# Embedding field interactions of second and third order feeding a three-layer perceptron

A Trainium2 kernel in raw Bass, and a series of changes to it. Each change is traced through the code, then its result is given.

The batch of 512 is handled in four chunks of 128, and five queues are ordered only by explicit semaphores. The gpsimd queue gathers embedding rows. The vector queue transposes them into `emb`, builds pair products in `prod`, and writes the D columns of `blk`; the scalar queue writes the E and F columns. The tensor queue builds and transposes combined weights (`u_y` and `u_m` before the contraction of the first chunk, `v_y` and `v_x` after it). For each chunk it contracts `prod` with `blk` in banks 0 to 3, sums z1 and z2 in banks 4 and 5, and runs the perceptron of the previous chunk in banks 6, 7, 4 and 5. The scalar queue empties every bank into SBUF, and the sync queue loads weights and moves cross terms into `m_x`.

## The inputs

The reference program's inputs, by name, type and shape:

~~~text
dense_ctx: float32 [512, 16]
ids: int32 [512, 26]
tbl_0: float32 [1000, 32]
tbl_1: float32 [125000, 32]
tbl_2: float32 [12500, 32]
tbl_3: float32 [125000, 32]
tbl_4: float32 [1250, 32]
tbl_5: float32 [125000, 32]
tbl_6: float32 [12500, 32]
tbl_7: float32 [1250, 32]
tbl_8: float32 [125000, 32]
tbl_9: float32 [1000, 32]
tbl_10: float32 [125000, 32]
tbl_11: float32 [12500, 32]
tbl_12: float32 [1000, 32]
tbl_13: float32 [125000, 32]
tbl_14: float32 [1250, 32]
tbl_15: float32 [1000, 32]
tbl_16: float32 [125000, 32]
tbl_17: float32 [12500, 32]
tbl_18: float32 [1000, 32]
tbl_19: float32 [12500, 32]
tbl_20: float32 [1000, 32]
tbl_21: float32 [1000, 32]
tbl_22: float32 [1250, 32]
tbl_23: float32 [1000, 32]
tbl_24: float32 [1000, 32]
tbl_25: float32 [1000, 32]
W_top1: float32 [272, 512]
b_top1: float32 [512]
W_top2: float32 [512, 256]
b_top2: float32 [256]
W_top3: float32 [256, 1]
L0_rec_W1: float32 [128, 26, 26]
L0_rec_b1: float32 [128]
L0_rec_W2: float32 [128, 128, 26]
L0_rec_b2: float32 [128]
~~~

## The kernel

This version passes the check below.

~~~python
import concourse.bass as bass
from concourse import mybir
from concourse.alu_op_type import AluOpType as ALU
from contextlib import ExitStack
FIELDS, K, BATCH, HID = 26, 32, 512, 128
CHUNK = 128
CHUNKS = BATCH // CHUNK
QUADS = 4
GROUPS = CHUNK // QUADS
STARTS, SIZES = (0, 10, 18), (10, 8, 8)
D, E, F = 0, 1, 2
PARTS = (E, F, D)
ND, NE, NF = SIZES
TRI = [n * (n + 1) // 2 for n in SIZES]
ROWS_AT = (0, TRI[0], TRI[0] + TRI[1])
ONE = sum(TRI)
NY = ONE + 1
NEF = NE * NF
NX = NEF + NE + NF
CY = FIELDS + 1
CX = ND + 1
PCOLS = NY + NX
CROSS = NEF + ND * (NE + NF)
MROWS = CROSS // 2
DEEP = ND // 2
RCOLS = NY + CROSS
WRAP = tuple(n // 2 - 1 for n in SIZES)
EMB_AT = (0, ND + WRAP[0], ND + NE + WRAP[0] + WRAP[1])
EMB_COLS = FIELDS + sum(WRAP)
YB, XB = 4, 8
U1, U2 = 512, 256
def shift_row(part, s):
    n = SIZES[part]
    return ROWS_AT[part] + (s * n if s <= n // 2 else (n - s) * n + s)
def tower_kernel(nc, dense_t, ids, tables, w_top1, b_top1, w_top2, b_top2, w_top3, w1, b1, w2t, b2, out):
    f32, i32 = mybir.dt.float32, mybir.dt.int32
    ACT = mybir.ActivationFunctionType
    assert NY == 128 and NEF == 64 and NE == NF and CROSS == NE * (ND + NF) + NF * ND and ND % 2 == 0
    with ExitStack() as ctx:
        def sb(name, shape, dt=f32):
            return ctx.enter_context(nc.sbuf_tensor(name, shape, dt))
        def sem(name):
            return ctx.enter_context(nc.semaphore(name))
        def view(t, offset, dims, at=0, parts=128):
            row = 1
            for n in t.shape[1:]:
                row *= n
            return bass.AP(t, at * row + offset, [[row, parts]] + [list(d) for d in dims])
        ids_all = sb("ids_all", [128, CHUNKS, FIELDS], i32)
        rows = sb("rows", [128, FIELDS, K])
        emb = sb("emb", [128, GROUPS, EMB_COLS])
        blk = sb("blk", [128, GROUPS, QUADS, CY])
        prod = sb("prod", [128, GROUPS, PCOLS])
        t_y = sb("t_y", [NY, CY, CHUNK])
        t_x = sb("t_x", [128, 1 + DEEP, CHUNK])
        t_f = sb("t_f", [128, ND, CHUNK])
        w1_raw = sb("w1_raw", [128, FIELDS, FIELDS])
        wq = sb("wq", [128, FIELDS, FIELDS])
        w2 = sb("w2", [128, FIELDS, HID])
        wq_y = sb("wq_y", [128, NY])
        wq_cross = sb("wq_cross", [128, 3, CROSS])
        r = sb("r", [128, FIELDS, RCOLS])
        s_x = sb("s_x", [128, ND, NEF])
        v_y = sb("v_y", [NY, FIELDS, HID])
        v_x = sb("v_x", [2 * NEF, DEEP, HID])
        u_y = sb("u_y", [NY, HID])
        u_m = sb("u_m", [MROWS, 2, HID])
        m_x = sb("m_x", [MROWS, 2, CHUNK])
        ident = sb("ident", [128, 128])
        b2_col = sb("b2_col", [128, 1])
        kb2 = sb("kb2", [128, 1])
        z = sb("z", [128, 2, CHUNK])
        dense = sb("dense", [16, BATCH])
        wt1 = sb("wt1", [128, 2, U1])
        wt1d = sb("wt1d", [16, U1])
        bt1 = sb("bt1", [128, U1 // 128])
        wt2 = sb("wt2", [128, U1 // 128, U2])
        bt2 = sb("bt2", [128, U2 // 128])
        wt3 = sb("wt3", [128, U2 // 128])
        h1 = sb("h1", [128, U1 // 128, CHUNK])
        h2 = sb("h2", [128, U2 // 128, CHUNK])
        y = sb("y", [1, BATCH])
        bank = [ctx.enter_context(nc.psum_tensor(f"bank{n}", [128, 512], f32)) for n in range(8)]
        ps_y, ps_x = bank[0:2], bank[2:4]
        ps_z = bank[4:6]
        ps_h1 = (bank[6], bank[7], bank[4], bank[5])
        ps_h2, ps_out = (bank[6], bank[7]), bank[4]
        ids_loaded, w1_loaded, w2_loaded, b1_loaded = sem("ids_loaded"), sem("w1_loaded"), sem("w2_loaded"), sem("b1_loaded")
        mlp_loaded, b2_loaded = sem("mlp_loaded"), sem("b2_loaded")
        rows_in = [sem(f"rows_in{p}") for p in range(3)]
        rows_used = [sem(f"rows_used{p}") for p in range(3)]
        presets = sem("presets")
        ident_ready = sem("ident_ready")
        dve_done = sem("dve_done")
        wq_ready = sem("wq_ready")
        cross_mm, cross_out = sem("cross_mm"), sem("cross_out")
        cross_added = sem("cross_added")
        turned, turned_out = sem("turned"), sem("turned_out")
        kb2_ready = sem("kb2_ready")
        pairs_ready = sem("pairs_ready")
        blk_copied = sem("blk_copied")
        prod_ready = sem("prod_ready")
        y_mm, x_mm = sem("y_mm"), sem("x_mm")
        y_out, x_out = sem("y_out"), sem("x_out")
        z2_mm, z1_mm, z2_out, z1_out = sem("z2_mm"), sem("z1_mm"), sem("z2_out"), sem("z1_out")
        m_moved = sem("m_moved")
        h1_mm, h1_out, h2_mm, h2_out = sem("h1_mm"), sem("h1_out"), sem("h2_mm"), sem("h2_out")
        out_mm, out_out, stored = sem("out_mm"), sem("out_out"), sem("stored")
        NYB, NXB = GROUPS // YB, GROUPS // XB
        TURN_U = [("uy", 0, 1), ("um", 0, 2)]
        TURN_V = [("vy", n, min(4, FIELDS - n)) for n in range(0, FIELDS, 4)] + [("vx", n, min(4, DEEP - n)) for n in range(0, DEEP, 4)]
        U1T, U2T = U1 // 128, U2 // 128
        M_LOADS = (1 + ND) * 16
        CROSS_BANKS = 6
        TURN_BANKS = (6, 7) + (5, 4, 6, 7, 0, 1, 2, 3, 4)
        GATED = 5
        block = ctx.enter_context(nc.Block())
        @block.sync
        def _(sp):
            sp.dma_start(ids_all[:, :, :], ids.rearrange("(c p) f -> p c f", p=CHUNK)).then_inc(ids_loaded, 16)
            sp.dma_start(w1_raw[:, :, :], w1).then_inc(w1_loaded, 16)
            half = FIELDS // 2
            sp.dma_start(w2[:, 0:half, :], w2t[:, 0:half, :]).then_inc(w2_loaded, 16)
            sp.dma_start(w2[:, half:, :], w2t[:, half:, :]).then_inc(w2_loaded, 16)
            sp.dma_start(wt1[:, :, :], w_top1[0:2 * HID, :].rearrange("(t p) n -> p t n", p=128)).then_inc(mlp_loaded, 16)
            sp.dma_start(wt1d[:, :], w_top1[2 * HID:, :]).then_inc(mlp_loaded, 16)
            sp.dma_start(dense[:, :], dense_t).then_inc(mlp_loaded, 16)
            sp.dma_start(wt2[:, :, :], w_top2.rearrange("(t p) n -> p t n", p=128)).then_inc(mlp_loaded, 16)
            sp.dma_start(bt1[:, :], b_top1).then_inc(mlp_loaded, 16)
            sp.dma_start(bt2[:, :], b_top2).then_inc(mlp_loaded, 16)
            sp.dma_start(wt3[:, :], w_top3).then_inc(mlp_loaded, 16)
            def move_m(c, first):
                sp.wait_ge(x_out, NXB * (c + 1))
                if not first:
                    sp.wait_ge(z1_mm, c)
                sp.dma_start(m_x[0:NEF, 0, :], t_x[NEF:2 * NEF, 0, :]).then_inc(m_moved, 16)
                for j in range(ND):
                    n, row = divmod(NEF + j * (NE + NF), MROWS)
                    sp.dma_start(m_x[row:row + NE + NF, n, :], t_f[NEF:NX, j, :]).then_inc(m_moved, 16)
            move_m(0, True)
            with sp.Fori(1, CHUNKS) as c:
                move_m(c, False)
            sp.wait_ge(out_out, CHUNKS)
            sp.dma_start(out, y[:, :]).then_inc(stored, 16)
            sp.wait_ge(stored, 16)
        MLP_LOADS = 7 * 16
        @block.gpsimd
        def _(pool):
            pool.memset(ident[:, :], 0.0).then_inc(ident_ready, 1)
            pool.wait_ge(ident_ready, 1)
            pool.affine_select(out=ident[:, :], in_=ident[:, :], compare_op=ALU.not_equal, fill=1.0, base=0,
                               pattern=[[-1, 128]], channel_multiplier=1).then_inc(ident_ready, 1)
            pool.wait_ge(ids_loaded, 16)
            for c in range(CHUNKS):
                for p in PARTS:
                    if c > 0:
                        pool.wait_ge(rows_used[p], c)
                    for f in range(STARTS[p], STARTS[p] + SIZES[p]):
                        pool.indirect_dma_start(
                            rows[:, f, :], None, tables[f],
                            bass.IndirectOffsetOnAxis(ap=ids_all[:, c, f:f + 1], axis=0)).then_inc(rows_in[p], 16)
        def diagonal(part, s):
            return view(wq, STARTS[part] * (FIELDS + 1) + s, [(FIELDS + 1, SIZES[part] - s)])
        def blk_views(p, q):
            here = slice(32 * q, 32 * q + 32)
            return (blk[here, :, q, 1 + STARTS[p]:1 + STARTS[p] + SIZES[p]],
                    emb[here, :, EMB_AT[p]:EMB_AT[p] + SIZES[p]])
        @block.vector
        def _(dve):
            steps = [0]
            def settle(instruction):
                steps[0] += 1
                instruction.then_inc(dve_done, 1)
                dve.wait_ge(dve_done, steps[0])
            dve.wait_ge(w1_loaded, 16)
            settle(dve.tensor_tensor(wq[:, :, :], w1_raw[:, :, :], w1_raw[:, :, :].rearrange("p a b -> p b a"), ALU.add))
            settle(dve.tensor_copy(view(wq, 0, [(FIELDS + 1, FIELDS)]), view(w1_raw, 0, [(FIELDS + 1, FIELDS)])))
            d0, e0, f0 = STARTS
            for p in range(3):
                for s in range(SIZES[p]):
                    at = shift_row(p, s)
                    dve.tensor_copy(wq_y[:, at:at + SIZES[p] - s], diagonal(p, s))
            def block_of(out_t, offset, a0, na, c0, nc_):
                step = nc_
                if isinstance(offset, tuple):
                    offset, step = offset
                return dve.tensor_copy(view(out_t, offset, [(step, na), (1, nc_)]), wq[:, a0:a0 + na, c0:c0 + nc_])
            block_of(wq_cross, 0, e0, NE, f0, NF)
            block_of(wq_cross, NEF, d0, ND, e0, NE + NF)
            block_of(wq_cross, (CROSS, ND + NF), e0, NE, d0, ND)
            block_of(wq_cross, (CROSS + ND, ND + NF), e0, NE, f0, NF)
            block_of(wq_cross, CROSS + NE * (ND + NF), f0, NF, d0, ND)
            block_of(wq_cross, 2 * CROSS, f0, NF, d0, ND + NE)
            block_of(wq_cross, 2 * CROSS + NF * (ND + NE), e0, NE, d0, ND).then_inc(wq_ready, 1)
            settle(dve.memset(blk[:, :, :, :], 0.0))
            for q in range(QUADS):
                dve.memset(blk[32 * q:32 * q + 32, :, q, 0:1], 1.0)
            dve.memset(prod[:, :, ONE:ONE + 1], 1.0).then_inc(presets, 1)
            def products(c, first):
                for p in PARTS:
                    at, size = STARTS[p], SIZES[p]
                    dve.wait_ge(rows_in[p], 16 * size * (c + 1))
                    col = EMB_AT[p]
                    if not first:
                        dve.wait_ge(blk_copied, 2 * c)
                    dve.transpose(emb[:, :, col + size:col + size + WRAP[p]].rearrange("p g f -> p f g"),
                                  rows[:, at:at + WRAP[p], :])
                    dve.transpose(emb[:, :, col:col + size].rearrange("p g f -> p f g"),
                                  rows[:, at:at + size, :]).then_inc(rows_used[p], 1)
                    dve.wait_ge(rows_used[p], c + 1)
                    if p == PARTS[0] and not first:
                        dve.wait_ge(x_mm, NXB * c)
                    if p == D:
                        for q in range(QUADS):
                            dve.tensor_copy(*blk_views(p, q))
                    n, rows_at, gs = size, ROWS_AT[p], (EMB_COLS, GROUPS)
                    shifts = (n + 1) // 2
                    last = dve.tensor_tensor(view(prod, rows_at, [(PCOLS, GROUPS), (n, shifts), (1, n)]),
                                             view(emb, col, [gs, (0, shifts), (1, n)]),
                                             view(emb, col, [gs, (1, shifts), (1, n)]), ALU.mult)
                    if n % 2 == 0:
                        last = dve.tensor_tensor(prod[:, :, rows_at + n * shifts:rows_at + n * shifts + n // 2],
                                                 emb[:, :, col:col + n // 2], emb[:, :, col + n // 2:col + n], ALU.mult)
                    if p == F:
                        dve.tensor_tensor(view(prod, NY, [(PCOLS, GROUPS), (NF, NE), (1, NF)]),
                                          view(emb, EMB_AT[E], [gs, (1, NE), (0, NF)]),
                                          view(emb, EMB_AT[F], [gs, (0, NE), (1, NF)]), ALU.mult)
                        last = dve.tensor_copy(view(prod, NY + NEF, [(PCOLS, GROUPS), (NE, 2), (1, NE)]),
                                               view(emb, EMB_AT[E], [gs, (EMB_AT[F] - EMB_AT[E], 2), (1, NE)]))
                        last.then_inc(pairs_ready, 1)
                last.then_inc(prod_ready, 1)
            products(0, True)
            dve.wait_ge(cross_out, FIELDS)
            other, single = NY, NY + NEF
            wide = ND + NE
            def add_cross(which):
                for s in range(which, ND):
                    rows_at = shift_row(D, s)
                    dst = view(r, e0 * RCOLS + rows_at, [(1, ND - s), (RCOLS, NE + NF)])
                    src = single + ((s * RCOLS) if which == 0 else s * (NE + NF))
                    dve.tensor_tensor(dst, dst, view(r, src, [(RCOLS + NE + NF, ND - s), (1, NE + NF)]), ALU.add)
                part_row = ROWS_AT[F] - ROWS_AT[E]
                part_src = NE * RCOLS
                for s in range(which, NE):
                    rows_at, n = shift_row(E, s), NE - s
                    src = e0 * RCOLS + other + ((s * RCOLS) if which == 0 else s * wide)
                    dst = view(r, rows_at, [(part_row, 2), (1, n), (RCOLS, ND)])
                    dve.tensor_tensor(dst, dst, view(r, src, [(part_src, 2), (RCOLS + wide, n), (1, ND)]), ALU.add)
                    dst = view(r, f0 * RCOLS + rows_at, [(part_row - part_src, 2), (1, n), (RCOLS, NE)])
                    dve.tensor_tensor(dst, dst, view(r, src + ND, [(part_src, 2), (RCOLS + wide, n), (1, NE)]), ALU.add)
                dst = view(r, NY, [(NF, NE), (1, NF), (RCOLS, ND)])
                tail = NY + NE * wide
                if which == 0:
                    src = view(r, f0 * RCOLS + tail, [(ND, NE), (RCOLS, NF), (1, ND)])
                else:
                    src = view(r, e0 * RCOLS + tail, [(RCOLS, NE), (ND, NF), (1, ND)])
                sum_t = dst if which == 0 else view(s_x, 0, [(NF, NE), (1, NF), (NEF, ND)])
                return dve.tensor_tensor(sum_t, dst, src, ALU.add)
            settle(add_cross(0))
            add_cross(1).then_inc(cross_added, 1)
            with dve.Fori(1, CHUNKS) as c:
                products(c, False)
        @block.scalar
        def _(act):
            act.dma_start(wq_y[:, ONE:ONE + 1], b1).then_inc(b1_loaded, 16)
            act.dma_start(b2_col[:, :], b2).then_inc(b2_loaded, 16)
            act.wait_ge(b2_loaded, 16)
            act.activation(kb2[:, :], b2_col[:, :], ACT.Copy, scale=float(K)).then_inc(kb2_ready, 1)
            act.wait_ge(kb2_ready, 1)
            def turn_out(turns, first):
                for n, (what, c0, m) in enumerate(turns):
                    dst = {"uy": None, "um": u_m, "vx": v_x, "vy": v_y}[what]
                    src = bank[TURN_BANKS[first + n]]
                    act.wait_ge(turned, first + n + 1)
                    if what == "uy":
                        ins = act.activation(u_y[:, :], src[0:NY, 0:HID], ACT.Copy)
                    else:
                        ins = act.activation(dst[:, c0:c0 + m, :].rearrange("p c h -> p (c h)"),
                                             src[0:dst.shape[0], 0:m * HID], ACT.Copy)
                    ins.then_inc(turned_out, 1)
            def blk_copy(c, first):
                for p in (E, F):
                    act.wait_ge(rows_used[p], c + 1)
                    if not first:
                        act.wait_ge(x_mm, NXB * c)
                    for q in range(QUADS):
                        ins = act.activation(*blk_views(p, q), ACT.Copy)
                    ins.then_inc(blk_copied, 1)
            def t_out(c, between=None):
                for n in range(NYB):
                    if between:
                        between(c - 1, n)
                    act.wait_ge(y_mm, NYB * c + n + 1)
                    act.activation(
                        view(t_y, n * YB, [(32, QUADS), (CHUNK, CY), (1, YB)], parts=NY),
                        view(ps_y[n % 2], 0, [(CY, QUADS), (1, CY), (QUADS * CY, YB)], parts=NY),
                        ACT.Copy).then_inc(y_out, 1)
                    if n % 2 == 1:
                        m = n // 2
                        act.wait_ge(x_mm, NXB * c + m + 1)
                        for dst, first_slot, first_col, step, cols, at, src_at, parts in (
                                (t_x, 0, 0, 2, 1 + DEEP, NEF, 0, NEF),
                                (t_x, 1, 1, 2, DEEP, 0, 0, NEF),
                                (t_f, 0, 1, 1, ND, NEF, NEF, NE + NF)):
                            ins = act.activation(
                                view(dst, first_slot * CHUNK + m * XB, [(32, QUADS), (CHUNK, cols), (1, XB)], at, parts),
                                view(ps_x[m % 2], first_col, [(CX, QUADS), (step, cols), (QUADS * CX, XB)], src_at, parts),
                                ACT.Copy)
                        ins.then_inc(x_out, 1)
            def z_out(c, which, mm, done, bias):
                act.wait_ge(mm, c + 1)
                if bias is None:
                    act.activation(z[:, which, :], ps_z[which][:, 0:CHUNK], ACT.Copy).then_inc(done, 1)
                else:
                    act.activation(z[:, which, :], ps_z[which][:, 0:CHUNK], ACT.Identity, bias=bias).then_inc(done, 1)
            def relu(c, tiles, mm, done, dst, src, bias):
                for t in range(tiles):
                    act.wait_ge(mm, tiles * c + t + 1)
                    act.activation(dst[:, t, :], src[t][:, 0:CHUNK], ACT.Relu,
                                   bias=bias[:, t:t + 1]).then_inc(done, 1)
            def out_copy(c):
                act.wait_ge(out_mm, c + 1)
                act.activation(y[0:1, bass.ts(c, CHUNK)], ps_out[0:1, 0:CHUNK], ACT.Copy).then_inc(out_out, 1)
            def perceptron(c, step):
                if step == 0:
                    relu(c, U1T, h1_mm, h1_out, h1, ps_h1, bt1)
                    relu(c, U2T, h2_mm, h2_out, h2, ps_h2, bt2)
                if step == 2:
                    out_copy(c)
            for c in range(FIELDS):
                act.wait_ge(cross_mm, c + 1)
                act.activation(r[:, c, :], bank[c % CROSS_BANKS][:, 0:RCOLS], ACT.Copy).then_inc(cross_out, 1)
                if c == FIELDS - GATED - 1:
                    turn_out(TURN_U, 0)
                    act.wait_ge(presets, 1)
                    blk_copy(0, True)
            t_out(0)
            turn_out(TURN_V, len(TURN_U))
            blk_copy(1, False)
            act.wait_ge(mlp_loaded, MLP_LOADS)
            z_out(0, 1, z2_mm, z2_out, kb2[:, 0:1])
            z_out(0, 0, z1_mm, z1_out, None)
            with act.Fori(1, CHUNKS - 1) as c:
                t_out(c, perceptron)
                blk_copy(c + 1, False)
                z_out(c, 1, z2_mm, z2_out, kb2[:, 0:1])
                z_out(c, 0, z1_mm, z1_out, None)
            t_out(CHUNKS - 1, perceptron)
            z_out(CHUNKS - 1, 1, z2_mm, z2_out, kb2[:, 0:1])
            z_out(CHUNKS - 1, 0, z1_mm, z1_out, None)
            for step in range(NYB):
                perceptron(CHUNKS - 1, step)
        @block.tensor
        def _(pe):
            part_of = [p for p in range(3) for _ in range(SIZES[p])]
            pe.wait_ge(wq_ready, 1)
            pe.wait_ge(w2_loaded, 32)
            pe.wait_ge(b1_loaded, 16)
            busy = {4: (turned_out, 2), 6: (y_out, NYB), 8: (x_out, NXB), 10: (turned_out, 4)}
            def turn(turns, first):
                for n, (what, c0, m) in enumerate(turns):
                    at = first + n
                    if at in busy:
                        pe.wait_ge(*busy[at])
                    ps = bank[TURN_BANKS[at]]
                    for j in range(m):
                        if what == "uy":
                            src = wq_y[:, :]
                        elif what == "um":
                            src = wq_cross[:, D, j * MROWS:(j + 1) * MROWS]
                        elif what == "vy":
                            src = r[:, c0 + j, 0:NY]
                        else:
                            src = view(s_x, 2 * (c0 + j) * NEF, [(1, 2 * NEF)])
                        ins = pe.transpose(ps[0:{"um": MROWS}.get(what, 128), j * HID:(j + 1) * HID], src, ident[:, :])
                    ins.then_inc(turned, 1)
            def t_matmuls(c, first, between=None):
                pe.wait_ge(prod_ready, c + 1)
                pe.wait_ge(blk_copied, 2 * (c + 1))
                for n in range(NYB):
                    if between:
                        between(c - 1, n)
                    if not first or n >= 2:
                        pe.wait_ge(y_out, NYB * c + n - 1)
                    for j in range(YB):
                        g = n * YB + j
                        ins = pe.matmul(ps_y[n % 2][0:NY, j * QUADS * CY:(j + 1) * QUADS * CY], prod[:, g, 0:NY],
                                        blk[:, g, :, :].rearrange("p q c -> p (q c)"), start=True, stop=True)
                    ins.then_inc(y_mm, 1)
                    if n % 2 == 1:
                        m = n // 2
                        if not first or m >= 2:
                            pe.wait_ge(x_out, NXB * c + m - 1)
                        for j in range(XB):
                            g = m * XB + j
                            ins = pe.matmul(ps_x[m % 2][0:NX, j * QUADS * CX:(j + 1) * QUADS * CX], prod[:, g, NY:],
                                            blk[:, g, :, 0:CX], start=True, stop=True)
                        ins.then_inc(x_mm, 1)
            def z2_matmuls(c, first):
                pe.wait_ge(y_out, NYB * (c + 1))
                if not first:
                    pe.wait_ge(z2_out, c)
                for j in range(FIELDS):
                    if first and j % 4 == 0:
                        pe.wait_ge(turned_out, len(TURN_U) + j // 4 + 1)
                    pe.matmul(ps_z[1][:, 0:CHUNK], v_y[:, j, :], t_y[:, 1 + j, :], start=(j == 0), stop=False)
                pe.wait_ge(x_out, NXB * (c + 1))
                if first:
                    pe.wait_ge(turned_out, len(TURN_U) + len(TURN_V))
                for j in range(DEEP):
                    ins = pe.matmul(ps_z[1][:, 0:CHUNK], v_x[:, j, :], t_x[:, 1 + j, :], start=False, stop=(j == DEEP - 1))
                ins.then_inc(z2_mm, 1)
            def z1_matmuls(c, first):
                if not first:
                    pe.wait_ge(out_out, c)
                pe.matmul(ps_z[0][:, 0:CHUNK], u_y[:, :], t_y[:, 0, :], start=True, stop=False)
                pe.wait_ge(m_moved, M_LOADS * (c + 1))
                for j in range(2):
                    ins = pe.matmul(ps_z[0][:, 0:CHUNK], u_m[:, j, :], m_x[:, j, :], start=False, stop=(j == 1))
                ins.then_inc(z1_mm, 1)
            def mlp1(c):
                pe.wait_ge(z2_out, c + 1)
                for t in range(U1T):
                    ps = ps_h1[t][:, 0:CHUNK]
                    pe.matmul(ps, wt1d[:, t * 128:(t + 1) * 128], dense[:, bass.ts(c, CHUNK)], start=True, stop=False)
                    pe.matmul(ps, wt1[:, 1, t * 128:(t + 1) * 128], z[:, 1, :], start=False, stop=False)
                    if t == 0:
                        pe.wait_ge(z1_out, c + 1)
                    pe.matmul(ps, wt1[:, 0, t * 128:(t + 1) * 128], z[:, 0, :], start=False, stop=True).then_inc(h1_mm, 1)
            def mlp2(c):
                for t in range(U2T):
                    for k in range(U1T):
                        if t == 0:
                            pe.wait_ge(h1_out, U1T * c + k + 1)
                        ins = pe.matmul(ps_h2[t][:, 0:CHUNK], wt2[:, k, t * 128:(t + 1) * 128],
                                        h1[:, k, :], start=(k == 0), stop=(k == U1T - 1))
                    ins.then_inc(h2_mm, 1)
            def mlp3(c):
                for k in range(U2T):
                    pe.wait_ge(h2_out, U2T * c + k + 1)
                    ins = pe.matmul(ps_out[0:1, 0:CHUNK], wt3[:, k:k + 1], h2[:, k, :], start=(k == 0), stop=(k == U2T - 1))
                ins.then_inc(out_mm, 1)
            def perceptron(c, step):
                if step == 1:
                    mlp3(c)
            for c in range(FIELDS):
                if c == FIELDS - GATED:
                    pe.wait_ge(ident_ready, 2)
                    turn(TURN_U, 0)
                    pe.wait_ge(pairs_ready, 1)
                if c >= CROSS_BANKS:
                    pe.wait_ge(cross_out, c - CROSS_BANKS + 1)
                ps = bank[c % CROSS_BANKS]
                pe.matmul(ps[:, 0:NY], w2[:, c, :], wq_y[:, :], start=True, stop=True)
                pe.matmul(ps[:, NY:RCOLS], w2[:, c, :], wq_cross[:, part_of[c], :], start=True, stop=True).then_inc(cross_mm, 1)
            pe.wait_ge(cross_out, FIELDS)
            t_matmuls(0, True)
            pe.wait_ge(cross_added, 1)
            turn(TURN_V, len(TURN_U))
            pe.wait_ge(mlp_loaded, MLP_LOADS)
            z2_matmuls(0, True)
            z1_matmuls(0, True)
            with pe.Fori(1, CHUNKS) as c:
                pe.wait_ge(pairs_ready, c + 1)
                mlp1(c - 1)
                mlp2(c - 1)
                t_matmuls(c, False, perceptron)
                z2_matmuls(c, False)
                z1_matmuls(c, False)
            mlp1(CHUNKS - 1)
            mlp2(CHUNKS - 1)
            mlp3(CHUNKS - 1)
def kernel(**inputs):
    import numpy as np
    import concourse.bacc as bacc
    from concourse.bass_utils import run_bass_kernel_spmd
    nc = bacc.Bacc("TRN2", target_bir_lowering=False, num_devices=1)
    laid_out = {
        "dense_t": np.ascontiguousarray(np.transpose(inputs["dense_ctx"])),
        "ids": np.ascontiguousarray(inputs["ids"]),
        "w_top1": np.ascontiguousarray(inputs["W_top1"]),
        "b_top1": np.ascontiguousarray(np.transpose(np.reshape(inputs["b_top1"], (4, 128)))),
        "w_top2": np.ascontiguousarray(inputs["W_top2"]),
        "b_top2": np.ascontiguousarray(np.transpose(np.reshape(inputs["b_top2"], (2, 128)))),
        "w_top3": np.ascontiguousarray(np.transpose(np.reshape(inputs["W_top3"], (2, 128)))),
        "w1": np.ascontiguousarray(inputs["L0_rec_W1"]),
        "b1": np.ascontiguousarray(np.reshape(inputs["L0_rec_b1"], (128, 1))),
        "w2t": np.ascontiguousarray(np.transpose(inputs["L0_rec_W2"], (1, 2, 0))),
        "b2": np.ascontiguousarray(np.reshape(inputs["L0_rec_b2"], (128, 1))),
    }
    for f in range(FIELDS):
        laid_out[f"tbl_{f}"] = np.ascontiguousarray(inputs[f"tbl_{f}"])
    dram = {name: nc.dram_tensor(name, a.shape, mybir.dt.from_np(a.dtype), kind="ExternalInput").ap()
            for name, a in laid_out.items()}
    out = nc.dram_tensor("scores", (1, BATCH), mybir.dt.float32, kind="ExternalOutput").ap()
    tower_kernel(nc, dram["dense_t"], dram["ids"], [dram[f"tbl_{f}"] for f in range(FIELDS)],
                 dram["w_top1"], dram["b_top1"], dram["w_top2"], dram["b_top2"], dram["w_top3"],
                 dram["w1"], dram["b1"], dram["w2t"], dram["b2"], out)
    result = run_bass_kernel_spmd(nc, [laid_out], core_ids=[0])
    return np.reshape(result.results[0]["scores"], (BATCH, 1))
~~~

## The check

Each version is built for the chip and then run in the instruction-level simulator with its race detector on. The run must end, and the outputs must be finite and agree with the reference within bounds. A version can fail by a data race (a PSUM bank conflict among them), a semaphore race, a deadlock, NaN or inf, wrong values, a read of memory that it has not written, or a refusal by the build. The simulator fills memory that was never written with NaN and refuses most reads of bytes that still belong to an earlier tile.

## Change 1, to the kernel above

~~~diff
--- before.py
+++ after.py
@@ -209,7 +209,7 @@
                                   rows[:, at:at + size, :]).then_inc(rows_used[p], 1)
                     dve.wait_ge(rows_used[p], c + 1)
                     if p == PARTS[0] and not first:
-                        dve.wait_ge(x_mm, NXB * c)
+                        dve.wait_ge(y_mm, NYB * c)
                     if p == D:
                         for q in range(QUADS):
                             dve.tensor_copy(*blk_views(p, q))
@@ -295,8 +295,8 @@
                         view(t_y, n * YB, [(32, QUADS), (CHUNK, CY), (1, YB)], parts=NY),
                         view(ps_y[n % 2], 0, [(CY, QUADS), (1, CY), (QUADS * CY, YB)], parts=NY),
                         ACT.Copy).then_inc(y_out, 1)
-                    if n % 2 == 1:
-                        m = n // 2
+                    if n < NXB:
+                        m = n
                         act.wait_ge(x_mm, NXB * c + m + 1)
                         for dst, first_slot, first_col, step, cols, at, src_at, parts in (
                                 (t_x, 0, 0, 2, 1 + DEEP, NEF, 0, NEF),
@@ -338,16 +338,16 @@
             turn_out(TURN_V, len(TURN_U))
             blk_copy(1, False)
             act.wait_ge(mlp_loaded, MLP_LOADS)
+            z_out(0, 0, z1_mm, z1_out, None)
             z_out(0, 1, z2_mm, z2_out, kb2[:, 0:1])
-            z_out(0, 0, z1_mm, z1_out, None)
             with act.Fori(1, CHUNKS - 1) as c:
                 t_out(c, perceptron)
                 blk_copy(c + 1, False)
+                z_out(c, 0, z1_mm, z1_out, None)
                 z_out(c, 1, z2_mm, z2_out, kb2[:, 0:1])
-                z_out(c, 0, z1_mm, z1_out, None)
             t_out(CHUNKS - 1, perceptron)
+            z_out(CHUNKS - 1, 0, z1_mm, z1_out, None)
             z_out(CHUNKS - 1, 1, z2_mm, z2_out, kb2[:, 0:1])
-            z_out(CHUNKS - 1, 0, z1_mm, z1_out, None)
             for step in range(NYB):
                 perceptron(CHUNKS - 1, step)
         @block.tensor
@@ -387,8 +387,8 @@
                         ins = pe.matmul(ps_y[n % 2][0:NY, j * QUADS * CY:(j + 1) * QUADS * CY], prod[:, g, 0:NY],
                                         blk[:, g, :, :].rearrange("p q c -> p (q c)"), start=True, stop=True)
                     ins.then_inc(y_mm, 1)
-                    if n % 2 == 1:
-                        m = n // 2
+                    if n < NXB:
+                        m = n
                         if not first or m >= 2:
                             pe.wait_ge(x_out, NXB * c + m - 1)
                         for j in range(XB):
@@ -396,7 +396,7 @@
                             ins = pe.matmul(ps_x[m % 2][0:NX, j * QUADS * CX:(j + 1) * QUADS * CX], prod[:, g, NY:],
                                             blk[:, g, :, 0:CX], start=True, stop=True)
                         ins.then_inc(x_mm, 1)
-            def z2_matmuls(c, first):
+            def z_matmuls(c, first):
                 pe.wait_ge(y_out, NYB * (c + 1))
                 if not first:
                     pe.wait_ge(z2_out, c)
@@ -404,29 +404,31 @@
                     if first and j % 4 == 0:
                         pe.wait_ge(turned_out, len(TURN_U) + j // 4 + 1)
                     pe.matmul(ps_z[1][:, 0:CHUNK], v_y[:, j, :], t_y[:, 1 + j, :], start=(j == 0), stop=False)
-                pe.wait_ge(x_out, NXB * (c + 1))
                 if first:
                     pe.wait_ge(turned_out, len(TURN_U) + len(TURN_V))
-                for j in range(DEEP):
-                    ins = pe.matmul(ps_z[1][:, 0:CHUNK], v_x[:, j, :], t_x[:, 1 + j, :], start=False, stop=(j == DEEP - 1))
-                ins.then_inc(z2_mm, 1)
-            def z1_matmuls(c, first):
-                if not first:
+                else:
                     pe.wait_ge(out_out, c)
                 pe.matmul(ps_z[0][:, 0:CHUNK], u_y[:, :], t_y[:, 0, :], start=True, stop=False)
                 pe.wait_ge(m_moved, M_LOADS * (c + 1))
                 for j in range(2):
                     ins = pe.matmul(ps_z[0][:, 0:CHUNK], u_m[:, j, :], m_x[:, j, :], start=False, stop=(j == 1))
                 ins.then_inc(z1_mm, 1)
+                pe.wait_ge(x_out, NXB * (c + 1))
+                for j in range(DEEP):
+                    ins = pe.matmul(ps_z[1][:, 0:CHUNK], v_x[:, j, :], t_x[:, 1 + j, :], start=False, stop=(j == DEEP - 1))
+                ins.then_inc(z2_mm, 1)
             def mlp1(c):
-                pe.wait_ge(z2_out, c + 1)
-                for t in range(U1T):
-                    ps = ps_h1[t][:, 0:CHUNK]
-                    pe.matmul(ps, wt1d[:, t * 128:(t + 1) * 128], dense[:, bass.ts(c, CHUNK)], start=True, stop=False)
-                    pe.matmul(ps, wt1[:, 1, t * 128:(t + 1) * 128], z[:, 1, :], start=False, stop=False)
-                    if t == 0:
-                        pe.wait_ge(z1_out, c + 1)
-                    pe.matmul(ps, wt1[:, 0, t * 128:(t + 1) * 128], z[:, 0, :], start=False, stop=True).then_inc(h1_mm, 1)
+                pe.wait_ge(z1_out, c + 1)
+                for tiles in (range(2), range(2, U1T)):
+                    for t in tiles:
+                        ps = ps_h1[t][:, 0:CHUNK]
+                        pe.matmul(ps, wt1d[:, t * 128:(t + 1) * 128], dense[:, bass.ts(c, CHUNK)], start=True, stop=False)
+                        pe.matmul(ps, wt1[:, 0, t * 128:(t + 1) * 128], z[:, 0, :], start=False, stop=False)
+                    if tiles[0] == 0:
+                        pe.wait_ge(z2_out, c + 1)
+                    for t in tiles:
+                        pe.matmul(ps_h1[t][:, 0:CHUNK], wt1[:, 1, t * 128:(t + 1) * 128], z[:, 1, :],
+                                  start=False, stop=True).then_inc(h1_mm, 1)
             def mlp2(c):
                 for t in range(U2T):
                     for k in range(U1T):
@@ -458,15 +460,13 @@
             pe.wait_ge(cross_added, 1)
             turn(TURN_V, len(TURN_U))
             pe.wait_ge(mlp_loaded, MLP_LOADS)
-            z2_matmuls(0, True)
-            z1_matmuls(0, True)
+            z_matmuls(0, True)
             with pe.Fori(1, CHUNKS) as c:
                 pe.wait_ge(pairs_ready, c + 1)
                 mlp1(c - 1)
                 mlp2(c - 1)
                 t_matmuls(c, False, perceptron)
-                z2_matmuls(c, False)
-                z1_matmuls(c, False)
+                z_matmuls(c, False)
             mlp1(CHUNKS - 1)
             mlp2(CHUNKS - 1)
             mlp3(CHUNKS - 1)
~~~

The change issues the x matmuls in the first NXB steps, runs z1 before z2's x terms, splits mlp1 in two passes, and has products wait on y_mm. Two things are to be checked: whether blk_copy, still waiting on x_mm, writes blk only after the chunk's last y matmul has read it, and whether mlp1 writes banks 4 and 5 only after both z_out copies have read them.

On the scalar queue `blk_copy(1, False)` follows `t_out(0)`, and in the loop `blk_copy(c + 1, False)` follows `t_out(c, perceptron)`. Step 7 of `t_out` waits for `y_mm` at NYB * c + 8, the last y batch of that chunk, and `blk_copy` itself waits for all four x batches. The vector queue's wait on `y_mm` at NYB * c also covers the x batches, which stand in steps 0 to 3: matmuls complete in program order (the Trainium skill, "TensorE: Matmul & The Clock Gate"). Every reader of `blk` and `prod` is therefore done before a rewrite.

`ps_z` is banks 4 and 5, and `ps_h1` is banks 6, 7, 4, 5. `mlp1` waits for `z1_out`, writes banks 6 and 7, waits for `z2_out`, and only then writes tiles 2 and 3. Both copies have finished by then. The scalar queue copies z1 first and the tensor queue raises `z1_mm` first, so no circle forms. In the first chunk `turned_out` at 2 + 9 = 11 precedes the `u_y` matmul, so bank 4's last turn has been read.

Verdict: it passes the check.

Result: the version passed the check.

## Change 2, on top of change 1

~~~diff
--- before.py
+++ after.py
@@ -282,7 +282,7 @@
                 for p in (E, F):
                     act.wait_ge(rows_used[p], c + 1)
                     if not first:
-                        act.wait_ge(x_mm, NXB * c)
+                        act.wait_ge(y_mm, NYB * c)
                     for q in range(QUADS):
                         ins = act.activation(*blk_views(p, q), ACT.Copy)
                     ins.then_inc(blk_copied, 1)
~~~

The change makes blk_copy wait on y_mm at NYB * c instead of x_mm at NXB * c before it overwrites the E and F columns of blk. Two things are to be checked: whether y_mm at that count implies that every y and x matmul of the earlier chunk has read blk, and whether y_mm can reach that count without any later instruction of the scalar queue.

`t_matmuls` raises `y_mm` once per step, eight times a chunk, so NYB * c is reached by step 7 of chunk c - 1. The x batches carry `if n < NXB:` and stand in steps 0 to 3 of the same queue, before that step. Matmuls complete in program order, so when the last y matmul has finished, all 32 y matmuls and all 32 x matmuls of the chunk have read `blk`. One count therefore covers both kinds of reader.

Step 7 of chunk c - 1 needs `y_out` at NYB * (c - 1) + 6, raised in step 5 of `t_out(c - 1)`. The largest x wait, for m = 3, needs `x_out` at NXB * (c - 1) + 2. Both stand before `blk_copy(c, False)` on the scalar queue. Step 7 of `t_out(c - 1)` has moreover already waited for `y_mm` at exactly NYB * c. The new wait is therefore met when the queue reaches it, and it needs nothing that the scalar queue issues later.

Verdict: it passes the check.

Result: the version passed the check.

## Change 3, on top of change 2

~~~diff
--- before.py
+++ after.py
@@ -90,6 +90,7 @@
         rows_in = [sem(f"rows_in{p}") for p in range(3)]
         rows_used = [sem(f"rows_used{p}") for p in range(3)]
         presets = sem("presets")
+        near = sem("near")
         ident_ready = sem("ident_ready")
         dve_done = sem("dve_done")
         wq_ready = sem("wq_ready")
@@ -113,7 +114,7 @@
         M_LOADS = (1 + ND) * 16
         CROSS_BANKS = 6
         TURN_BANKS = (6, 7) + (5, 4, 6, 7, 0, 1, 2, 3, 4)
-        GATED = 5
+        GATED = 9
         block = ctx.enter_context(nc.Block())
         @block.sync
         def _(sp):
@@ -397,26 +398,29 @@
                                             blk[:, g, :, 0:CX], start=True, stop=True)
                         ins.then_inc(x_mm, 1)
             def z_matmuls(c, first):
-                pe.wait_ge(y_out, NYB * (c + 1))
-                if not first:
-                    pe.wait_ge(z2_out, c)
-                for j in range(FIELDS):
-                    if first and j % 4 == 0:
-                        pe.wait_ge(turned_out, len(TURN_U) + j // 4 + 1)
-                    pe.matmul(ps_z[1][:, 0:CHUNK], v_y[:, j, :], t_y[:, 1 + j, :], start=(j == 0), stop=False)
+                pe.wait_ge(x_out, NXB * (c + 1))
                 if first:
                     pe.wait_ge(turned_out, len(TURN_U) + len(TURN_V))
                 else:
+                    pe.wait_ge(z2_out, c)
+                for j in range(DEEP):
+                    pe.matmul(ps_z[1][:, 0:CHUNK], v_x[:, j, :], t_x[:, 1 + j, :], start=(j == 0), stop=False)
+                pe.wait_ge(y_out, NYB * (c + 1))
+                def z2_from_y(columns):
+                    for j in columns:
+                        ins = pe.matmul(ps_z[1][:, 0:CHUNK], v_y[:, j, :], t_y[:, 1 + j, :],
+                                        start=False, stop=(j == FIELDS - 1))
+                    return ins
+                late = FIELDS - 4
+                z2_from_y(range(late))
+                if not first:
                     pe.wait_ge(out_out, c)
                 pe.matmul(ps_z[0][:, 0:CHUNK], u_y[:, :], t_y[:, 0, :], start=True, stop=False)
                 pe.wait_ge(m_moved, M_LOADS * (c + 1))
                 for j in range(2):
                     ins = pe.matmul(ps_z[0][:, 0:CHUNK], u_m[:, j, :], m_x[:, j, :], start=False, stop=(j == 1))
                 ins.then_inc(z1_mm, 1)
-                pe.wait_ge(x_out, NXB * (c + 1))
-                for j in range(DEEP):
-                    ins = pe.matmul(ps_z[1][:, 0:CHUNK], v_x[:, j, :], t_x[:, 1 + j, :], start=False, stop=(j == DEEP - 1))
-                ins.then_inc(z2_mm, 1)
+                z2_from_y(range(late, FIELDS)).then_inc(z2_mm, 1)
             def mlp1(c):
                 pe.wait_ge(z1_out, c + 1)
                 for tiles in (range(2), range(2, U1T)):
@@ -449,7 +453,7 @@
                 if c == FIELDS - GATED:
                     pe.wait_ge(ident_ready, 2)
                     turn(TURN_U, 0)
-                    pe.wait_ge(pairs_ready, 1)
+                    pe.wait_ge(rows_in[D], 16 * (ND - 3))
                 if c >= CROSS_BANKS:
                     pe.wait_ge(cross_out, c - CROSS_BANKS + 1)
                 ps = bank[c % CROSS_BANKS]
~~~

The change reorders z_matmuls to begin with the v_x terms, sets GATED to 9, declares near, and gates the late cross matmuls on rows_in[D]. Two things are to be checked: whether the wait for rows_in[D] at 16 * (ND - 3) is well defined while ND gathers increment that semaphore, and whether ps_z[1] takes each v_x and v_y term once in a single accumulation group.

In chunk 0 the gpsimd queue issues the ten D gathers without a wait between them, and each carries `.then_inc(rows_in[p], 16)` on the same semaphore. The total is 160, while the new line waits for 16 * (10 - 3) = 112. Sixteen engines each post single increments as their share lands, and increments of a later transfer can fill the count of an earlier one (the Trainium skill, "DMA: Bandwidth & Descriptors"). Thus 112 may come from the first seven gathers or from pieces of all ten. The wait names no definite set of finished gathers. The vector queue's wait for 16 * size * (c + 1) has no such ambiguity, since it asks for the whole 160.

`ps_z[1]` takes five `v_x` terms, starting at j = 0, then `v_y` 0 to 21 and 22 to 25, stopping at 25. That group is whole.

The gated cross matmuls read `w2`, `wq_y` and `wq_cross`, which no gather writes, so a chip would lose no value. The wait itself still breaks the semaphore rule.

Verdict: it fails with a semaphore race.

Result: the version failed with a semaphore race.

~~~text
SemaphoreRace: PE (I-987) waits for semaphore $106 rows_in0 >= 112, which can be met by Pool (I-160) (incremented it to 16), Pool (I-163) (incremented it to 32), Pool (I-166) (incremented it to 48), Pool (I-169) (incremented it to 64), Pool (I-172) (incremented it to 80), Pool (I-175) (incremented it to 96), Pool (I-178) (incremented it to 112) and also by Pool (I-169) (incremented it to 64), Pool (I-172) (incremented it to 80), Pool (I-175) (incremented it to 96), Pool (I-178) (incremented it to 112), Pool (I-181) (incremented it to 128), Pool (I-184) (incremented it to 144), Pool (I-187) (incremented it to 160): on hardware the wait may pass after either.
~~~

## Change 4, on top of change 2

~~~diff
--- before.py
+++ after.py
@@ -209,7 +209,7 @@
                                   rows[:, at:at + size, :]).then_inc(rows_used[p], 1)
                     dve.wait_ge(rows_used[p], c + 1)
                     if p == PARTS[0] and not first:
-                        dve.wait_ge(y_mm, NYB * c)
+                        dve.wait_ge(x_mm, NXB * c)
                     if p == D:
                         for q in range(QUADS):
                             dve.tensor_copy(*blk_views(p, q))
~~~

The change makes products wait on x_mm at NXB * c instead of y_mm at NYB * c before it writes the next chunk's products. Two things are to be checked: whether every y matmul of the earlier chunk has read prod before products overwrites it, and whether those matmuls have also read the D columns of blk before the vector engine's tensor_copy rewrites them.

In the version it starts from, `t_matmuls` issues x batches only under `if n < NXB:`, so `x_mm` reaches NXB * c after step 3 of chunk c - 1. Steps 4 to 7 still follow with y matmuls that read `prod[:, g, 0:NY]` for g = 16 to 31. For c = 1, `products` waits for `rows_in`, for `blk_copied` at 2, raised by `blk_copy(0, True)` before any y matmul, and for `x_mm` at 4. None of these waits covers steps 4 to 7. The E `tensor_tensor` then writes 32 columns from `ROWS_AT[E]` = 55 in all 32 groups, while the matmul of step 4 at g = 16 may still have to read columns 0 to 127 there.

The D copies into `blk` come later in the same pass, with no wait on `y_mm` either. The y matmuls read all 27 columns of `blk`, so this is a second fault. The E product comes first in the vector queue, so `prod` is where order is first missing. Chunk 0 could be contracted with chunk 1's products.

Verdict: it fails with a data race.

Result: the version failed with a data race.

~~~text
RaceCondition: Single-core race (core 0)
WRITE(prod) without proper synchronization with prior op READ(prod) which is PE instruction #104, but this WRITE is only synchronized with PE instructions through #103.
Prior Instruction I-1070 :  PE Matmult wait:S[y_out]>=3 out=[dt.float32@bank0_set:[[512, 128], [1, 108]]] in=[dt.float32@blk_set+1728:[[3456, 128], [1, 108]], dt.float32@prod_set+3328:[[6656, 128], [1, 128]]] start_tensor_calc=True stop_tensor_calc=True tile_size=(128, 128) tile_position=(0, 0) 
Current Instruction I-574 : DVE TensorTensor wait:S[x_mm]>=R[DVE_tmp_571] out=[dt.float32@prod_set+55:[[6656, 128], [208, 32], [1, 32]]] in=[dt.float32@emb_set+14:[[1152, 128], [36, 32], [0, 4], [1, 8]], dt.float32@emb_set+14:[[1152, 128], [36, 32], [1, 4], [1, 8]]] op=AluOpType.mult 
~~~

## Change 5, on top of change 2

~~~diff
--- before.py
+++ after.py
@@ -90,6 +90,7 @@
         rows_in = [sem(f"rows_in{p}") for p in range(3)]
         rows_used = [sem(f"rows_used{p}") for p in range(3)]
         presets = sem("presets")
+        one_ready = sem("one_ready")
         ident_ready = sem("ident_ready")
         dve_done = sem("dve_done")
         wq_ready = sem("wq_ready")
@@ -113,7 +114,8 @@
         M_LOADS = (1 + ND) * 16
         CROSS_BANKS = 6
         TURN_BANKS = (6, 7) + (5, 4, 6, 7, 0, 1, 2, 3, 4)
-        GATED = 5
+        WARM_AT = 5
+        GATED = 10
         block = ctx.enter_context(nc.Block())
         @block.sync
         def _(sp):
@@ -159,6 +161,8 @@
                         pool.indirect_dma_start(
                             rows[:, f, :], None, tables[f],
                             bass.IndirectOffsetOnAxis(ap=ids_all[:, c, f:f + 1], axis=0)).then_inc(rows_in[p], 16)
+                        if c == 0 and f == STARTS[D] + WARM_AT - 1:
+                            pool.memset(prod[:, :, ONE:ONE + 1], 1.0).then_inc(one_ready, 1)
         def diagonal(part, s):
             return view(wq, STARTS[part] * (FIELDS + 1) + s, [(FIELDS + 1, SIZES[part] - s)])
         def blk_views(p, q):
@@ -194,8 +198,8 @@
             block_of(wq_cross, 2 * CROSS + NF * (ND + NE), e0, NE, d0, ND).then_inc(wq_ready, 1)
             settle(dve.memset(blk[:, :, :, :], 0.0))
             for q in range(QUADS):
-                dve.memset(blk[32 * q:32 * q + 32, :, q, 0:1], 1.0)
-            dve.memset(prod[:, :, ONE:ONE + 1], 1.0).then_inc(presets, 1)
+                ins = dve.memset(blk[32 * q:32 * q + 32, :, q, 0:1], 1.0)
+            ins.then_inc(presets, 1)
             def products(c, first):
                 for p in PARTS:
                     at, size = STARTS[p], SIZES[p]
@@ -397,26 +401,29 @@
                                             blk[:, g, :, 0:CX], start=True, stop=True)
                         ins.then_inc(x_mm, 1)
             def z_matmuls(c, first):
-                pe.wait_ge(y_out, NYB * (c + 1))
-                if not first:
-                    pe.wait_ge(z2_out, c)
-                for j in range(FIELDS):
-                    if first and j % 4 == 0:
-                        pe.wait_ge(turned_out, len(TURN_U) + j // 4 + 1)
-                    pe.matmul(ps_z[1][:, 0:CHUNK], v_y[:, j, :], t_y[:, 1 + j, :], start=(j == 0), stop=False)
+                pe.wait_ge(x_out, NXB * (c + 1))
                 if first:
                     pe.wait_ge(turned_out, len(TURN_U) + len(TURN_V))
                 else:
+                    pe.wait_ge(z2_out, c)
+                for j in range(DEEP):
+                    pe.matmul(ps_z[1][:, 0:CHUNK], v_x[:, j, :], t_x[:, 1 + j, :], start=(j == 0), stop=False)
+                pe.wait_ge(y_out, NYB * (c + 1))
+                def z2_from_y(columns):
+                    for j in columns:
+                        ins = pe.matmul(ps_z[1][:, 0:CHUNK], v_y[:, j, :], t_y[:, 1 + j, :],
+                                        start=False, stop=(j == FIELDS - 1))
+                    return ins
+                late = FIELDS - 4
+                z2_from_y(range(late))
+                if not first:
                     pe.wait_ge(out_out, c)
                 pe.matmul(ps_z[0][:, 0:CHUNK], u_y[:, :], t_y[:, 0, :], start=True, stop=False)
                 pe.wait_ge(m_moved, M_LOADS * (c + 1))
                 for j in range(2):
                     ins = pe.matmul(ps_z[0][:, 0:CHUNK], u_m[:, j, :], m_x[:, j, :], start=False, stop=(j == 1))
                 ins.then_inc(z1_mm, 1)
-                pe.wait_ge(x_out, NXB * (c + 1))
-                for j in range(DEEP):
-                    ins = pe.matmul(ps_z[1][:, 0:CHUNK], v_x[:, j, :], t_x[:, 1 + j, :], start=False, stop=(j == DEEP - 1))
-                ins.then_inc(z2_mm, 1)
+                z2_from_y(range(late, FIELDS)).then_inc(z2_mm, 1)
             def mlp1(c):
                 pe.wait_ge(z1_out, c + 1)
                 for tiles in (range(2), range(2, U1T)):
@@ -449,7 +456,7 @@
                 if c == FIELDS - GATED:
                     pe.wait_ge(ident_ready, 2)
                     turn(TURN_U, 0)
-                    pe.wait_ge(pairs_ready, 1)
+                    pe.wait_ge(one_ready, 1)
                 if c >= CROSS_BANKS:
                     pe.wait_ge(cross_out, c - CROSS_BANKS + 1)
                 ps = bank[c % CROSS_BANKS]
~~~

The change moves the memset of prod's ONE column to gpsimd among the gathers, gates the late cross matmuls on its one_ready, sets GATED to 10, and starts z_matmuls with the v_x terms. Two things are to be checked: whether one_ready orders that memset before every matmul that reads the ONE column, and whether ps_z[1] takes each v_x and v_y term once in one group.

Column `ONE` = 127 of `prod` is read only by the y matmuls, through `prod[:, g, 0:NY]`; the x matmuls begin at column 128. The gpsimd memset carries `one_ready` itself, so the increment marks its completion. The tensor queue waits for `one_ready` in its cross loop at c = 16, before `t_matmuls(0, True)` and every later chunk. The products fill columns 0 to 54, 55 to 90, 91 to 126 and 128 to 207, so the ones persist. The memset stands after the fifth D gather of chunk 0, which has no `rows_used` wait, so the tensor queue cannot hold it up. `presets` moves to the last `blk` memset, and the zero fill is settled before that.

`ps_z[1]` takes `v_x` 0 to 4, starting at 0, then `v_y` 0 to 21, and after the z1 group `v_y` 22 to 25, stopping at 25. These 31 terms enter bank 5 once each, while z1 uses bank 4. `z1_mm` precedes `z2_mm`, which is the order of the scalar copies.

Verdict: it passes the check.

Result: the version passed the check.
